# A change to a kernel

A Trainium2 kernel in Tile for eight cores. Each change is traced through the code before it is run; then its result is given, and at the end why.

## The reference

~~~python
import numpy as np
import jax
import jax.numpy as jnp
def _softmax(x, axis=-1):
    return jax.nn.softmax(x, axis=axis)
def _gelu(x):
    return jax.nn.gelu(x, approximate=True)
def _silu(x):
    return jax.nn.silu(x)
def _sigmoid(x):
    return jax.nn.sigmoid(x)
def _layernorm(x, axis=-1, eps=1e-05):
    m = jnp.mean(x, axis=axis, keepdims=True)
    v = jnp.var(x, axis=axis, keepdims=True)
    return (x - m) / jnp.sqrt(v + eps)
def _scatter_add(tgt, idx, src, axis=0):
    return tgt.at[idx].add(src)
def _segment_sum(src, seg, n):
    return jax.ops.segment_sum(src, seg, n)
kernel_name = 'mk_vit_tower_d1_tok_img256_r4_f80869'
def setup_float32(seed: int=0):
    np.random.seed(seed)
    _w = jnp.asarray
    def _rec_inputs():
        import jax
        import jax.numpy as jnp
        _rk = jax.random.key(0)
        x = 7.22013e-05 + 1.00017 * jax.random.normal(jax.random.fold_in(_rk, 1), (16, 1, 224, 224), jnp.float32)
        return x
    x = _rec_inputs()
    def _L0_tok_setup():
        import jax, jax.numpy as jnp
        import numpy as np
        P = 8
        C = 1
        D = 64
        key = jax.random.key(0)
        k1, k2, k3 = jax.random.split(key, 3)
        x = jax.random.normal(k1, (128, C, 64, 64), dtype=jnp.float32)
        patch_dim = P * P * C
        bound = 1.0 / np.sqrt(patch_dim)
        W = jax.random.uniform(k2, (D, patch_dim), dtype=jnp.float32, minval=-bound, maxval=bound)
        b = jax.random.uniform(k3, (D,), dtype=jnp.float32, minval=-bound, maxval=bound)
        return {'x': x, 'W': W, 'b': b}
    _L0_tok_all = _L0_tok_setup()
    _L0_tok_in = {k: v for k, v in _L0_tok_all.items() if k in ('W', 'b')}
    del _L0_tok_all
    def _L0_attn_setup():
        import jax, jax.numpy as jnp
        import numpy as np
        SEQ, BATCH, IN, HID = (512, 64, 64, 64)
        key = jax.random.key(0)
        k1, k2, k3, k4, k5 = jax.random.split(key, 5)
        s = 1.0 / np.sqrt(HID)
        return {'x_in': jax.random.normal(k1, (SEQ, BATCH, IN), dtype=jnp.float32), 'W_ih': jax.random.uniform(k2, (HID, IN), jnp.float32, -s, s), 'W_hh': jax.random.uniform(k3, (HID, HID), jnp.float32, -s, s), 'b_ih': jax.random.uniform(k4, (HID,), jnp.float32, -s, s), 'b_hh': jax.random.uniform(k5, (HID,), jnp.float32, -s, s)}
    _L0_attn_all = _L0_attn_setup()
    _L0_attn_in = {k: v for k, v in _L0_attn_all.items() if k in ('W_ih', 'W_hh', 'b_ih', 'b_hh')}
    del _L0_attn_all
    def _L0_ffn_setup():
        import jax, jax.numpy as jnp
        import numpy as np
        B, S, H, F, E, K = (8, 1024, 64, 128, 16, 2)
        EPS = 1e-05
        key = jax.random.key(0)
        ks = jax.random.split(key, 9)
        sc = 0.02
        return {'x': jax.random.normal(ks[0], (B, S, H), dtype=jnp.float32), 'gate_w': jax.random.normal(ks[1], (H, E), dtype=jnp.float32) * sc, 'gate_b': jnp.zeros((E,), dtype=jnp.float32), 'w1': jax.random.normal(ks[2], (E, H, F), dtype=jnp.float32) * sc, 'b1': jnp.zeros((E, F), dtype=jnp.float32), 'w2': jax.random.normal(ks[3], (E, F, H), dtype=jnp.float32) * sc, 'b2': jnp.zeros((E, H), dtype=jnp.float32), 'gamma': jnp.ones((H,), dtype=jnp.float32), 'beta': jnp.zeros((H,), dtype=jnp.float32)}
    _L0_ffn_all = _L0_ffn_setup()
    _L0_ffn_in = {k: v for k, v in _L0_ffn_all.items() if k in ('gate_w', 'gate_b', 'w1', 'b1', 'w2', 'b2', 'gamma', 'beta')}
    del _L0_ffn_all
    return {'x': x, 'L0_tok_W': _L0_tok_in['W'], 'L0_tok_b': _L0_tok_in['b'], 'L0_attn_W_ih': _L0_attn_in['W_ih'], 'L0_attn_W_hh': _L0_attn_in['W_hh'], 'L0_attn_b_ih': _L0_attn_in['b_ih'], 'L0_attn_b_hh': _L0_attn_in['b_hh'], 'L0_ffn_gate_w': _L0_ffn_in['gate_w'], 'L0_ffn_gate_b': _L0_ffn_in['gate_b'], 'L0_ffn_w1': _L0_ffn_in['w1'], 'L0_ffn_b1': _L0_ffn_in['b1'], 'L0_ffn_w2': _L0_ffn_in['w2'], 'L0_ffn_b2': _L0_ffn_in['b2'], 'L0_ffn_gamma': _L0_ffn_in['gamma'], 'L0_ffn_beta': _L0_ffn_in['beta']}
def reference_float32(x, L0_tok_W, L0_tok_b, L0_attn_W_ih, L0_attn_W_hh, L0_attn_b_ih, L0_attn_b_hh, L0_ffn_gate_w, L0_ffn_gate_b, L0_ffn_w1, L0_ffn_b1, L0_ffn_w2, L0_ffn_b2, L0_ffn_gamma, L0_ffn_beta):
    import jax
    import jax.numpy as jnp
    def _L0_tok_ref(x, W, b):
        import jax, jax.numpy as jnp
        import numpy as np
        P = 8
        C = 1
        D = 64
        B, c, h, w = x.shape
        p = P
        xp = x.reshape(B, c, h // p, p, w // p, p)
        xp = jnp.transpose(xp, (0, 2, 4, 3, 5, 1))
        xp = xp.reshape(B, h // p * (w // p), p * p * c)
        return jnp.einsum('bnk,dk->bnd', xp, W) + b
    def _L0_attn_ref(x_in, W_ih, W_hh, b_ih, b_hh):
        import jax, jax.numpy as jnp
        import numpy as np
        SEQ, BATCH, IN, HID = (512, 64, 64, 64)
        xp = jnp.einsum('tbi,hi->tbh', x_in, W_ih) + b_ih + b_hh
        h0 = jnp.zeros((x_in.shape[1], W_hh.shape[0]), dtype=x_in.dtype)
        def step(h, xp_t):
            h_new = jnp.tanh(xp_t + h @ W_hh.T)
            return (h_new, h_new)
        _, hiddens = jax.lax.scan(step, h0, xp)
        return hiddens
    def _L0_ffn_ref(x, gate_w, gate_b, w1, b1, w2, b2, gamma, beta):
        import jax, jax.numpy as jnp
        import numpy as np
        B, S, H, F, E, K = (8, 1024, 64, 128, 16, 2)
        EPS = 1e-05
        gate_logits = x @ gate_w + gate_b
        topk_vals, topk_idx = jax.lax.top_k(gate_logits, K)
        topk_w = jax.nn.softmax(topk_vals, axis=-1)
        h = jax.nn.relu(jnp.einsum('bsh,ehf->bsef', x, w1) + b1)
        expert_out = jnp.einsum('bsef,efh->bseh', h, w2) + b2
        sel = jnp.take_along_axis(expert_out, topk_idx[:, :, :, None], axis=2)
        moe = jnp.sum(topk_w[..., None] * sel, axis=2)
        y = x + moe
        mu = jnp.mean(y, axis=-1, keepdims=True)
        var = jnp.var(y, axis=-1, keepdims=True)
        return (y - mu) / jnp.sqrt(var + EPS) * gamma + beta
    h = _L0_tok_ref(x, L0_tok_W, L0_tok_b)
    h = h + _L0_attn_ref(_layernorm(h, axis=-1), L0_attn_W_ih, L0_attn_W_hh, L0_attn_b_ih, L0_attn_b_hh)
    h = h + _L0_ffn_ref(_layernorm(h, axis=-1), L0_ffn_gate_w, L0_ffn_gate_b, L0_ffn_w1, L0_ffn_b1, L0_ffn_w2, L0_ffn_b2, L0_ffn_gamma, L0_ffn_beta)
    return h
_drawn_inputs = setup_float32
def setup_float32(seed=0):
    import zlib
    import numpy as np
    out = dict(_drawn_inputs(seed))
    spreads = {'L0_ffn_gate_b': (0.0, 0.1),
     'L0_ffn_b1': (0.0, 0.8),
     'L0_ffn_b2': (0.0, 0.1),
     'L0_ffn_gamma': (1.0, 0.2),
     'L0_ffn_beta': (0.0, 0.1)}
    factors = {'L0_ffn_w1': 6.298, 'L0_ffn_w2': 4.721}
    for name, (base, spread) in spreads.items():
        noise = np.random.default_rng([zlib.crc32(name.encode()), seed]).standard_normal(out[name].shape)
        drawn = base * np.exp(spread * noise) if base else spread * noise
        out[name] = jnp.asarray(drawn.astype(out[name].dtype))
    for name, factor in factors.items():
        out[name] = (out[name] * factor).astype(out[name].dtype)
    return out
def setup_inputs():
    return {k: jnp.asarray(v).astype(jnp.bfloat16) for k, v in setup_float32(0).items()}
def reference(**inputs):
    out = reference_float32(**{k: v.astype(jnp.float32) for k, v in inputs.items()})
    return jax.tree.map(lambda v: v.astype(jnp.bfloat16), out)
~~~

## The kernel

This version passes the check below. Parts that the changes do not touch are left out, as marked.

~~~python
from contextlib import ExitStack
import ml_dtypes
import numpy as np
import concourse.bass as bass
from concourse import mybir
F32 = mybir.dt.float32
BF16 = mybir.dt.bfloat16
F16 = mybir.dt.float16
ACTF = mybir.ActivationFunctionType
ALU = mybir.AluOpType
PSUM = bass.MemoryType.PSUM
T, E = 16, 16
CH = [(0, 4), (4, 4), (8, 4), (12, 4)]
EPS = 1e-5
def input_shard_spec():
    return {"x": (None, None, ("core_a", "core_b"), "hbm")}
def _constants():
    q = np.zeros((64, 64), np.float64)
    for m in range(63):
        q[m, : m + 1] = 1.0
        q[m, m + 1] = -(m + 1)
        q[m] /= np.sqrt((m + 1) * (m + 2))
# ... lines 23 to 35 left out
        c[s, 5, :64] = np.eye(64)
        c[s, 5, 64:] = np.eye(64)
    return c.reshape(128, 768).astype(np.float16)
def _selectors():
    c = np.zeros((68, 17, 128), np.float16)
    for j in range(2):
        for e in range(17):
            c[17 * j + e, e, 64 * j : 64 * j + 63] = 1.0
            c[34 + 17 * j + e, e, 64 * j + 63] = 1.0
    return c.reshape(68, 17 * 128)
class Planner:
    TAIL = dict(PE=0.18, ACT=0.14, DVE=0.13, POOL=0.08, SP=0.0)
    def __init__(self):
        self.ops = []
        self.done = {}
        self.slots = dict(z=4, m=2, y0=1, y1=1)
    def ready(self, **at):
        self.done.update(at)
    def op(self, name, pri, eng, fn, after="", take=(), give=(), tail=None):
        self.ops.append((pri, len(self.ops), name, eng, fn, after.split(), take, give, tail))
    def awaited(self, e, pri, now, end):
        for o in self.todo:
            if o[0] > pri - 1.5:
                return False
            if e in o[3] and len(o[3]) == 1:
                t = max([self.done.get(a, 1e9) for a in o[5]], default=0.0)
                if now < t < end - 0.05:
                    return True
        return False
    def run(self):
        todo = sorted(self.ops, key=lambda o: o[:2])
        self.todo = todo
        free = dict.fromkeys(self.TAIL, 0.0)
        events = []
        now, order = 0.0, []
        while todo:
            for e in [e for e in events if e[0] <= now]:
                events.remove(e)
                for tag in e[1]:
                    self.slots[tag] += 1
            started, held = False, set()
            for o in todo:
                pri, _, name, eng, fn, after, take, give, tail = o
                if any(self.done.get(a, 1e9) > now for a in after):
                    continue
                if held & set(take) or any(self.slots[t] < take.count(t) for t in take):
                    held |= set(take)
                    continue
                idle = [e for e in eng if free[e] <= now and not self.awaited(e, pri, now, now + eng[e])]
                if not idle:
                    continue
                e = min(idle, key=lambda x: eng[x])
                for t in take:
                    self.slots[t] -= 1
                free[e] = now + eng[e]
                end = free[e] + (self.TAIL[e] if tail is None else tail)
                self.done[name] = end
                if give:
                    events.append((end, give))
                todo.remove(o)
                self.todo = todo
                order.append(o)
                fn(e)
                started = True
                break
            if not started:
                later = [t for t in list(free.values()) + list(self.done.values()) + [e[0] for e in events] if t > now]
                assert later, [o[2] for o in todo][:20]
                now = min(later)
def kernel(tc, ins, outs):
    with tc.manual_schedule():
        _body(tc, ins, outs)
def _body(tc, ins, outs):
    nc = tc.nc
    out = outs[0]
    PE, ACT, DVE, POOL, SP = nc.tensor, nc.scalar, nc.vector, nc.gpsimd, nc.sync
    ENG = dict(ACT=ACT, DVE=DVE, POOL=POOL)
# ... lines 113 to 117 left out
    with ExitStack() as ctx:
        pool = ctx.enter_context(tc.tile_pool(name="sb", bufs=1))
        wk = ctx.enter_context(tc.tile_pool(name="wk", bufs=2))
        ps = ctx.enter_context(tc.tile_pool(name="ps", bufs=1, space=PSUM))
        dp = ctx.enter_context(tc.tile_pool(name="dp", bufs=1, space=bass.MemoryType.DRAM))
        def sb(shape, dt, name):
            return pool.tile(shape, dt, name=name)
        def bank(name, tag, shape=(128, 512), dt=F32):
            return ps.tile(list(shape), dt, name=name, tag=tag, bufs=dict(z=4, m=2).get(tag, 1))
        def mm(o, lhsT, rhs, start, stop):
            PE.matmul(o, lhsT=lhsT, rhs=rhs, start=start, stop=stop, skip_group_check=True)
        def mm1(o, lhsT, rhs):
            PE.matmul(o, lhsT=lhsT, rhs=rhs, start=True, stop=True)
        xin = sb([112, 8, 112], BF16, "xin")
        identb = sb([128, 128], BF16, "identb")
        cstA = sb([128, 3, 128], F16, "cstA")
        cstB = sb([128, 3, 128], F16, "cstB")
        sel = sb([68, 17, 128], F16, "sel")
        W = sb([64, 2, 64], BF16, "W")
        Wih = sb([64, 64], BF16, "Wih")
        Whh = sb([64, 2, 64], BF16, "Whh")
        bcol = sb([65, 1], BF16, "bcol")
        bhc = sb([128, 1], BF16, "bhc")
        boc = sb([128, 1], BF16, "boc")
        gamb = sb([128, 1], BF16, "gamb")
        w1r = sb([65, 16, 128], BF16, "w1r")
        gwr = sb([64, 16], BF16, "gwr")
        gbr = sb([98, 16], BF16, "gbr")
        w2r = sb([128, 16, 64], BF16, "w2r")
        b2r = sb([128, 2, 64], BF16, "b2r")
        def two(name):
            return ins[name][:, :].unsqueeze(1).broadcast_to([64, 2, 64])
        def col(name):
            return ins[name][:].unsqueeze(1)
        dum = sb([1, 2], F32, "dum")
        nhalf = sb([98, 4], F32, "nhalf")
        WqB = sb([128, 128], F16, "WqB")
        WTB = sb([128, 128], BF16, "WTB")
        WhhB = sb([128, 128], BF16, "WhhB")
        WihB = sb([128, 128], F16, "WihB")
        gqB = sb([128, 32], F16, "gqB")
        GG = [sb([98, 2, 128], F16, f"GG{k}") for k in range(2)]
        c3 = cdram[:, :].rearrange("p (s c) -> p s c", s=6)
        SP.dma_start(out=xin[:], in_=ins["x"][:, 0].rearrange("t (i p) w -> (t i) p w", p=8))
        ACT.dma_start(out=cstA[:], in_=c3[:, 0:3])
        DVE.memset(dum[:, 0:1], 0.0)
        ACT.activation(out=dum[:, 1:2], in_=dum[:, 0:1], func=ACTF.Tanh)
        SP.dma_start(out=W[:], in_=two("L0_tok_W"))
        for t_ in (WqB, WihB, WhhB, WTB, gqB, b2r):
            DVE.memset(t_[:], 0.0)
        DVE.memset(bcol[64:65, :], 1.0)
        POOL.dma_start(out=bcol[0:64, :], in_=col("L0_tok_b"))
        SP.dma_start(out=Wih[:], in_=ins["L0_attn_W_ih"][:, :])
        SP.dma_start(out=Whh[:], in_=two("L0_attn_W_hh"))
        POOL.dma_start(out=bhc[0:64, :], in_=col("L0_attn_b_ih"))
        POOL.dma_start(out=bhc[64:128, :], in_=col("L0_attn_b_hh"))
        SP.dma_start(out=w1r[0:64], in_=ins["L0_ffn_w1"].rearrange("e h f -> h e f"))
        SP.dma_start(out=w1r[64:65], in_=ins["L0_ffn_b1"][:, :].unsqueeze(0))
        SP.dma_start(out=cstB[:], in_=c3[:, 3:6])
        SP.dma_start(out=w2r[:], in_=ins["L0_ffn_w2"].rearrange("e f h -> f e h"))
        SP.dma_start(out=gwr[:], in_=ins["L0_ffn_gate_w"][:, :])
        SP.dma_start(out=gbr[:], in_=ins["L0_ffn_gate_b"][:].unsqueeze(0).broadcast_to([98, 16]))
        SP.dma_start(out=sel[:], in_=sdram[:, :].rearrange("p (s c) -> p s c", s=17))
        SP.dma_start(out=b2r[34:50, 0, :], in_=ins["L0_ffn_b2"][:, :])
        SP.dma_start(out=b2r[51:67, 1, :], in_=ins["L0_ffn_b2"][:, :])
        for j in (0, 64):
            SP.dma_start(out=gamb[j : j + 64, :], in_=col("L0_ffn_gamma"))
        SP.dma_start(out=boc[0:64, :], in_=col("L0_ffn_beta"))
        SP.dma_start(out=boc[64:128, :], in_=col("L0_tok_b"))
        SP.dma_start(out=identb[:], in_=idram[:, :])
        POOL.memset(nhalf[:], -0.5)
        for k in range(2):
            POOL.memset(GG[k][:], 0.0)
            POOL.memset(GG[k][:, :, 50:51], 1.0)
            POOL.memset(GG[k][:, :, 67:68], 1.0)
        C1, IDH = cstA[:, 0, :], cstA[:, 1, :]
        V12, V3 = cstA[:, 2, 0:2], cstA[:, 2, 2:4]
        QTB, QB, DUP = cstB[:, 0, :], cstB[:, 1, :], cstB[:, 2, :]
        Wd = W[:].rearrange("d a k -> d (a k)")
        Whd = Whh[:].rearrange("d a k -> d (a k)")
        def cp(e, out, in_):
            (ACT.copy if e == "ACT" else ENG[e].tensor_copy)(out=out, in_=in_)
        EITHER = lambda n: dict(ACT=0.055 + n / 1200, DVE=0.066 + n / 960)
        S = {}
        def blk_ops(name, pri, dst, src, after, w=64, give=()):
            for j in range(2):
                op(
                    f"{name}{j}", pri, EITHER(w),
                    lambda e, j=j: cp(e, dst[64 * j : 64 * j + 64, w * j : w * j + w], src()[64 * j : 64 * j + 64]),
                    after + (f" {name}0" if j else ""), give=give if j else (),
                )
        plan.ready(
            xin=2.85, cstA=3.2, W=3.3, bcol=3.2, bhc=4.0, Wih=3.8, Whh=4.4, w1r=6.1, cstB=6.4, w2r=7.9,
            gwr=8.0, gbr=8.1, sel=9.2, b2r=9.2, gamb=10.2, boc=11.4, identb=11.9,
        )
        xp = sb([112, 7, 2, 8, 8], BF16, "xp")
        xT = sb([128, T, 7, 7], BF16, "xT")
        ihT = sb([64, 64], BF16, "ihT")
        for a in range(2):
            op(f"xp{a}", 0, dict(DVE=0.185), lambda e, a=a: DVE.tensor_copy(
                out=xp[:, :, a],
                in_=xin[:].rearrange("n p (j a q) -> n j a p q", a=2, q=8)[:, :, a],
            ), "xin")
        def wq(e):
            S["wq"] = bank("wq", "y0")
            mm1(S["wq"][:, 0:64], Wd, C1[0:64, 0:64])
        op("wq", 0, dict(PE=0.054), wq, "W cstA", ["y0"])
        blk_ops("WqB", 0, WqB, lambda: S["wq"][:, 0:64], "wq", give=["y0"])
        def transposes(h):
            j0, j1 = ((0, 4), (4, 7))[h]
            def fn(e):
                S["xt", h] = bank(f"xt{h}", "z", (128, 4, 112))
                for j in range(j0, j1):
                    mm1(
                        S["xt", h][:, j - j0, :], xp[:, j].rearrange("n a p q -> n (a p q)"),
                        IDH[0:112, 0:112],
                    )
            op(f"tr{h}", 0, dict(PE=0.094 * (j1 - j0)), fn, "xp0 xp1 cstA", ["z"])
        def xT_copy(h, t0, t1, eng, pri):
            j0, j1 = ((0, 4), (4, 7))[h]
            op(
                f"xT{h}{t0}", pri, {k: v for k, v in EITHER(7 * (t1 - t0) * (j1 - j0)).items() if k in eng},
                lambda e: cp(
                    e, xT[:, t0:t1, :, j0:j1].rearrange("k t i j -> k (t i) j"),
                    S["xt", h][:, 0 : j1 - j0, 7 * t0 : 7 * t1].rearrange("k j n -> k n j"),
                ),
                f"tr{h}" + (f" xT{h}0" if t0 else ""), give=["z"] if t0 else [],
            )
        for h in range(2):
# ... lines 247 to 249 left out
        def wi(e):
            S["wi"] = bank("wi", "y1")
            mm1(S["wi"][0:64, 0:64], Wih[:], IDH[0:64, 0:64])
            mm1(S["wi"][:, 64:128], Whd, IDH[0:64, 0:64])
        def wh(e):
            S["wh"] = bank("wh", "z")
            mm1(S["wh"][:, 0:64], C1[0:64, :], ihT[:])
        op("wi", 3, dict(PE=0.11), wi, "Wih Whh cstA", ["y1"])
        op("ihT", 3, EITHER(64), lambda e: cp(e, ihT[:], S["wi"][0:64, 0:64]), "wi")
        blk_ops("WhhB", 4, WhhB, lambda: S["wi"][:, 64:128], "wi ihT", give=["y1"])
        op("wh", 3, dict(PE=0.054), wh, "ihT", ["z"])
        blk_ops("WihB", 3, WihB, lambda: S["wh"][:, 0:64], "wh", give=["z"])
        def xTs(t0, n):
            return xT[:, t0 : t0 + n].rearrange("k t i j -> k (t i j)")
        def var_mm(sq, var_w, v_ps, n):
            for k in range(n):
                mm1(v_ps[:, 2 * k : 2 * k + 2], sq[:, 98 * k : 98 * k + 98], var_w)
        def eps_add(v_ps, n, name):
            vs = wk.tile([98, 2 * n], F32, name=f"vs{name}", tag=f"vs{n}")
            DVE.tensor_scalar(out=vs[:], in0=v_ps, scalar1=EPS, scalar2=None, op0=ALU.add)
            return vs
        def rsqrt(vs, n, name, dt):
            rs = wk.tile([98, 2 * n], dt, name=f"rs{name}", tag=f"rs{n}{dt}")
            POOL.tensor_tensor(out=rs[:], in0=vs[:], in1=nhalf[:, 0 : 2 * n], op=ALU.pow)
            return rs
        def spread(rs, b_ps, n):
            for k in range(n):
                for j in range(2):
                    mm1(
                        b_ps[64 * j : 64 * j + 64, 98 * k : 98 * k + 98],
                        rs[:, 2 * k + j : 2 * k + j + 1].broadcast_to([98, 64]), IDH[0:98, 0:98],
                    )
        u1 = [sb([128, 196], F16, f"u1_{g}") for g in range(4)]
        def bias_q(o, n):
            return (o, C1[0:65, :], bcol[:].broadcast_to([65, n]))
        def ln1(g):
            def h_mm(e):
                S["h", g] = bank(f"h{g}", "z", (128, 196))
                mm(*bias_q(S["h", g][:], 196), True, False)
                mm(S["h", g][:], WqB[:], xTs(4 * g, 4), False, True)
            def square(e):
                S["sq", g] = wk.tile([128, 196], BF16, name=f"sqa{g}", tag=f"sqa{g}", bufs=1)
                ACT.activation(out=S["sq", g][:], in_=S["h", g][:], func=ACTF.Square)
            def v1_copy(e):
                S["v1", g] = wk.tile([128, 196], F32, name=f"v1_{g}", tag=f"v1_{g}", bufs=1)
                cp(e, S["v1", g][:], S["h", g][:])
            def var(e):
                S["vb", g] = bank(f"vb{g}", "m")
                var_mm(S["sq", g], V12, S["vb", g][0:98, 0:4], 2)
            def eps(e):
                S["vs", g] = eps_add(S["vb", g][0:98, 0:4], 2, f"a{g}")
            def pw(e):
                S["rs", g] = rsqrt(S["vs", g], 2, f"a{g}", F16)
            def spr(e):
                S["sp", g] = bank(f"sp{g}", "z", (128, 196))
                spread(S["rs", g], S["sp", g], 2)
            def mul(e):
                DVE.tensor_tensor(out=u1[g][:], in0=S["v1", g][:], in1=S["sp", g][:], op=ALU.mult)
            def x_bias(e):
                S["rnn", g // 2] = bank(f"rnn{g // 2}", ("m", "y0")[g // 2], (128, 8, 49))
                mm(
                    S["rnn", g // 2][:].rearrange("k t n -> k (t n)"), DUP,
                    bhc[:].broadcast_to([128, 392]), True, False,
                )
            def x_part(e):
                dst = S["rnn", g // 2][:, 4 * (g % 2) : 4 * (g % 2) + 4].rearrange("k t n -> k (t n)")
                mm(dst, WihB[:], u1[g][:], False, False)
# ... lines 317 to 330 left out
        R = [sb([128, n, 49], F16, f"R{c}") for c, (t0, n) in enumerate(CH)]
# ... lines 332 to 334 left out
            def step(e):
                c, tl = where[t - 1]
                mm(dst(), WhhB[:], R[c][:, tl, :], False, True)
            def tanh(e):
                c, tl = where[t]
                ACT.activation(out=R[c][:, tl, :], in_=dst(), func=ACTF.Tanh)
# ... lines 341 to 356 left out
        b2h = sb([128, 128], F16, "b2h")
        gamf = sb([128, 1], F32, "gamf")
        def w1_prep(k):
            def m_(e):
                S["w1", k] = bank(f"w1p{k}", "z")
                mm1(S["w1", k][:], C1[0:65, :], w1r[:, 4 * k : 4 * k + 4, :].rearrange("h e f -> h (e f)"))
            def c_(e):
                w1d = w1q[:, 4 * k : 4 * k + 4, :].rearrange("h e f -> h (e f)")
                if e == "DVE":
                    DVE.tensor_scalar(out=w1d, in0=S["w1", k][:], scalar1=0.5, scalar2=None, op0=ALU.mult)
                else:
                    ACT.mul(out=w1d, in_=S["w1", k][:], mul=0.5)
            op(f"w1m{k}", 12 + 0.5 * k, dict(PE=0.43), m_, "w1r", ["z"])
            op(f"w1q{k}", 12 + 0.5 * k, EITHER(512), c_, f"w1m{k}", give=["z"])
        for k in range(4):
            w1_prep(k)
        def gqm(e):
            S["gq"] = bank("gqp", "z")
            mm1(S["gq"][:, 0:16], C1[0:64, :], gwr[:])
        op("gqm", 9, dict(PE=0.03), gqm, "gwr", ["z"])
        blk_ops("gqB", 9, gqB, lambda: S["gq"][:, 0:16], "gqm", 16, give=["z"])
        op("gbf", 9, dict(POOL=0.18), lambda e: POOL.tensor_copy(
            out=gbf[:], in_=gbr[:].unsqueeze(1).broadcast_to([98, 4, 16])), "gbr")
        def center(dst, src, s_, m_, a, b, name, pri, after):
            n = b - a
            op(f"{name}a", pri, dict(DVE=0.07 + n * 0.067), lambda e: DVE.reduce_sum(
                out=s_[:, a:b], in_=src[:, a:b], axis=mybir.AxisListType.X), after)
            op(f"{name}b", pri, dict(POOL=0.2), lambda e: POOL.tensor_scalar(
                out=m_[:, a:b], in0=s_[:, a:b], scalar1=1.0 / 64, scalar2=None, op0=ALU.mult), f"{name}a")
            op(f"{name}c", pri, dict(POOL=0.1 + n * 0.115), lambda e: POOL.tensor_tensor(
                out=dst[:, a:b], in0=src[:, a:b],
                in1=m_[:, a:b].unsqueeze(2).broadcast_to([128, n, 64]), op=ALU.subtract), f"{name}b")
# ... lines 389 to 391 left out
        op("b2h", 17, dict(POOL=0.49), lambda e: POOL.tensor_scalar(
            out=b2h[:], in0=b2c[:].rearrange("k a h -> k (a h)"), scalar1=0.5, scalar2=None, op0=ALU.mult),
            "b2c")
        op("gamf", 18, dict(POOL=0.12), lambda e: POOL.tensor_copy(out=gamf[:], in_=gamb[:]), "gamb")
        def wtm(e):
            S["wt"] = bank("wtp", "z")
            mm1(S["wt"][:, 0:64], Wd, IDH[0:64, 0:64])
        op("wtm", 17, dict(PE=0.054), wtm, "r7", ["z"])
        blk_ops("WTB", 17, WTB, lambda: S["wt"][:, 0:64], "wtm", give=["z"])
        v16 = [sb([128, 49 * n], F16, f"v16_{c}") for c, (t0, n) in enumerate(CH)]
        gT = [sb([128, 49 * n], F16, f"gT{c}") for c, (t0, n) in enumerate(CH)]
        gB, gdr = {}, {}
        for c, (t0, n) in enumerate(CH):
            if c:
                gB[c] = sb([128, 17, 49 * n], F16, f"gB{c}")
                gdr[c] = dp.tile([68, 49 * n], F16, name=f"gdr{c}")
        def gate(c, p):
            t0, n = CH[c]
            cw, nk = 49 * n, n // 2
            G = 2 * nk
            L = {}
# ... lines 413 to 415 left out
            def q_mm(e):
                L["q"] = bank(f"q{c}", "m")
                L["qp"], L["vp"] = L["q"][:, 0:cw], L["q"][0:98, 200 : 200 + G]
                mm(*bias_q(L["qp"], cw), True, False)
                mm(L["qp"], WqB[:], xTs(t0, n), False, False)
                mm(L["qp"], QTB, R[c][:].rearrange("k t n -> k (t n)"), False, True)
            def v_copy(e):
                cp(e, v16[c][:], L["qp"])
            def square(e):
                L["sq"] = wk.tile([128, cw], BF16, name=f"sqb{c}", tag="sqb")
                ENG[e].tensor_tensor(out=L["sq"][:], in0=v16[c][:], in1=v16[c][:], op=ALU.mult)
            def logits(e):
                for k in range(nk):
                    mm1(
                        L["q"][0:98, 256 + 32 * k : 288 + 32 * k], v16[c][:, 98 * k : 98 * k + 98],
                        gqB[:],
                    )
            def var(e):
                var_mm(L["sq"], V12, L["vp"], nk)
            def eps(e):
                L["vs"] = eps_add(L["vp"], nk, f"b{c}")
            def pw(e):
                L["rs"] = rsqrt(L["vs"], nk, f"b{c}", F32)
                L["rs4"] = L["rs"][:].rearrange("n (k a) -> n k a", k=nk)
            def rs_col(e):
                POOL.tensor_copy(out=sc[:, :, :, 16], in_=L["rs4"])
            def scale(e):
                L["lr"] = wk.tile([98, G, 16], F32, name=f"lr{c}", tag="lr")
                DVE.tensor_tensor(
                    out=L["lr"][:],
                    in0=L["q"][0:98, 256 : 256 + 16 * G].rearrange("n (g e) -> n g e", g=G),
                    in1=L["rs"][:].unsqueeze(2).broadcast_to([98, G, 16]), op=ALU.mult,
                )
            def bias(e):
                L["lg"] = wk.tile([98, G, 16], F32, name=f"lg{c}", tag="lg")
                ENG[e].tensor_tensor(out=L["lg"][:], in0=L["lr"][:], in1=gbf[:, 0:G], op=ALU.add)
            def top(e):
                L["mx"] = wk.tile([98, G, 8], F32, name=f"mx{c}", tag="mx")
                for k in range(G):
                    DVE.max(out=L["mx"][:, k, :], in_=L["lg"][:, k, :])
            def mean(e):
                L["sm"] = wk.tile([98, G], F32, name=f"sm{c}", tag="sm")
                ENG[e].tensor_tensor(
                    out=L["sm"][:], in0=L["mx"][:, :, 0], in1=L["mx"][:, :, 1], op=ALU.add
                )
            def mask(e):
                L["mk"] = wk.tile([98, G, 16], F32, name=f"mk{c}", tag="mk")
                DVE.tensor_tensor(
                    out=L["mk"][:], in0=L["lg"][:],
                    in1=L["mx"][:, :, 1:2].broadcast_to([98, G, 16]), op=ALU.is_ge,
                )
            def diff(e):
                L["dl"] = wk.tile([98, G, 16], F32, name=f"dl{c}", tag="dl")
                DVE.scalar_tensor_tensor(
                    out=L["dl"][:], in0=L["sm"][:].unsqueeze(2).broadcast_to([98, G, 16]),
                    scalar=-0.5, in1=L["lg"][:], op0=ALU.mult, op1=ALU.add,
                )
            def tanh(e):
                L["th"] = wk.tile([98, G, 16], F32, name=f"th{c}", tag="th")
                ACT.activation(out=L["th"][:], in_=L["dl"][:], func=ACTF.Tanh)
            def plain(e):
                for a in range(2):
                    DVE.scalar_tensor_tensor(
                        out=gp[:, :, a, 0:16],
                        in0=L["th"][:].rearrange("n (k a) e -> n k a e", a=2)[:, :, a, :],
                        scalar=1.0, in1=L["mk"][:].rearrange("n (k a) e -> n k a e", a=2)[:, :, a, :],
                        op0=ALU.add, op1=ALU.mult,
                    )
            def scaled(e):
                ENG[e].tensor_tensor(
                    out=sc[:, :, :, 0:16], in0=gp[:, :, :, 0:16],
                    in1=L["rs4"].unsqueeze(3).broadcast_to([98, nk, 2, 16]), op=ALU.mult,
                )
            def trans(e):
                L["t"] = bank(f"t{c}", "m", (128, cw))
                for k in range(nk):
                    mm1(L["t"][:, 98 * k : 98 * k + 98], gg[:, k, :], IDH[0:98, 0:98])
            def g_copy(e):
                cp(e, gT[c][:], L["t"][:])
            def put(e):
                SP.dma_start(out=gdr[c][:], in_=gT[c][0:68, :])
            def get(e):
                for d0, d1, r0 in ((0, 63, 0), (63, 64, 34)):
                    for j in range(2):
                        SP.dma_start(
                            out=gB[c][64 * j + d0 : 64 * j + d1].rearrange("p e n -> p (e n)"),
                            in_=gdr[c][r0 + 17 * j : r0 + 17 * j + 17, :].rearrange("e n -> (e n)")
                            .unsqueeze(0).broadcast_to([d1 - d0, 17 * cw]),
                        )
            DP = (lambda d, pl: dict(DVE=d)) if c == 0 else (lambda d, pl: dict(DVE=d, POOL=pl))
            f = n / 4
            N = lambda s: f"{s}{c}"
# ... lines 508 to 515 left out
            op(N("rc"), p + 0.1, dict(POOL=0.126), rs_col, N("p") + (f" tt{c - 2}" if c > 1 else ""))
            op(N("sc"), p, dict(DVE=0.135), scale, N("p"), give=["m"])
            op(N("bi"), p, DP(0.135, 0.275), bias, N("sc") + " gbf")
            op(N("tp"), p, dict(DVE=0.085 * G), top, N("bi"))
# ... lines 520 to 522 left out
            op(N("th"), p, dict(ACT=0.147), tanh, N("df"))
            op(N("pl"), p, dict(DVE=0.204), plain, N("th") + " " + N("mk") + (f" tt{c - 2}" if c > 1 else ""))
            op(N("sd"), p, DP(0.135, 0.25), scaled, N("pl"))
            op(N("tt"), p, dict(PE=0.17), trans, N("sd") + " " + N("rc"), ["m"])
            op(N("gT"), p, EITHER(cw), g_copy, N("tt"), give=["m"])
            if c:
                op(N("put"), p, dict(SP=0.4), put, N("gT"), tail=1.7)
                op(N("get"), p, dict(SP=1.6), get, N("put"), tail=3.4)
        def moe(c, p0, P):
            t0, n = CH[c]
            cw = 49 * n
            ge = 392 // cw
            NG = 16 // ge
            L = {}
            def xs_alloc(e):
                L["xs"] = wk.tile([128, 17, cw], F16, name=f"xs{c}", tag=f"xs{n}")
            def spread_gates(e, e0, ne):
                L["gb", e0] = bank(f"gb{c}_{e0}", "z", (128, ge, cw))
                for i in range(ne):
                    mm1(L["gb", e0][:, i], sel[:, e0 + i, :], gT[c][0:68, :])
            def xs_psum(e, e0, ne):
                b_ = L["gb", e0]
                DVE.tensor_tensor(
                    out=L["xs"][:, e0 : e0 + ne, :],
                    in0=v16[c][:].unsqueeze(1).broadcast_to([128, ne, cw]), in1=b_[:, 0:ne], op=ALU.mult,
                )
            def xs_sbuf(e, e0, ne):
                DVE.tensor_tensor(
                    out=L["xs"][:, e0 : e0 + ne, :],
                    in0=v16[c][:].unsqueeze(1).broadcast_to([128, ne, cw]),
                    in1=gB[c][:, e0 : e0 + ne, :], op=ALU.mult,
                )
            def first(e, p):
                L["z", p] = [bank(f"z{c}_{p}_{j}", "z", (128, ge, cw)) for j in range(2)]
                for el in range(ge):
                    x = ge * p + el
                    for j in range(2):
                        for f in range(2):
                            mm(
                                L["z", p][j][64 * f : 64 * f + 64, el],
                                w1q[64 * j : 64 * j + 64, x, 64 * f : 64 * f + 64],
                                L["xs"][64 * j : 64 * j + 64, x, :], True, True,
                            )
            def evac(e, p, j):
                h_ = wk.tile([128, ge * cw], BF16, name=f"h{c}_{p}_{j}", tag="h", bufs=16)
                L["h", p, j] = h_
                hd = h_[:].rearrange("f (e n) -> f e n", e=ge)
                if e == "DVE":
                    DVE.tensor_relu(out=hd, in_=L["z", p][j][:])
                else:
                    ACT.activation(out=hd, in_=L["z", p][j][:], func=ACTF.Relu)
            def second(e, p):
                if p == 0:
                    L["y"] = [bank(f"y{c}_{r}", f"y{r}", (128, cw)) for r in range(2)]
                for el in range(ge):
                    x = ge * p + el
                    for j in range(2):
                        for r in range(2):
                            mm(
                                L["y"][r][64 * j : 64 * j + 64, :],
                                w2c[64 * r : 64 * r + 64, x, :],
                                L["h", p, j][64 * r : 64 * r + 64, el * cw : (el + 1) * cw],
                                x == 0, x == 15 and r == 1,
                            )
            def rest(e):
                mm(L["y"][0][:], b2h[:], gT[c][:], False, False)
                mm(L["y"][0][:], QB, L["xs"][:, 16, :], False, True)
            N = lambda s, *a: f"{s}{c}" + "".join(f"_{x}" for x in a)
            sem = 392 / 1200
            for p in range(NG):
                ne = ge if p < NG - 1 or c == 0 else ge + 1
                pr = p0 + p * P
                if c == 0:
                    op(N("gb", p), pr - 1.0, dict(PE=sem), lambda e, p=p: spread_gates(e, ge * p, ge), N("gT") + " sel", ["z"])
                    op(N("xs", p), pr - 1.0, dict(DVE=0.477), lambda e, p=p: (xs_alloc(e) if p == 0 else None, xs_psum(e, ge * p, ge)), N("gb", p), give=["z"])
                else:
                    op(N("xs", p), pr - 1.5, dict(DVE=0.07 + 0.102 * ne * n / 4), lambda e, p=p, ne=ne: (xs_alloc(e) if p == 0 else None, xs_sbuf(e, ge * p, ne)),
                       N("get") + " " + N("v") + (f" rest{c - 2}" if c > 1 else ""))
                op(N("f", p), pr, dict(PE=sem), lambda e, p=p: first(e, p), N("xs", p) + f" w1q{(ge * p) // 4}" + (" " + N("f", p - 1) if p else ""), ["z", "z"])
                for j in range(2):
                    op(N("h", p, j), pr + 0.3, EITHER(392), lambda e, p=p, j=j: evac(e, p, j), N("f", p) + (f" s_{c - 1}_{p}" if c else ""), give=["z"])
                op(N("s_", p), pr + 1.0, dict(PE=sem), lambda e, p=p: second(e, p),
                   N("h", p, 0) + " " + N("h", p, 1) + f" w2{(ge * p) // 4}c" + (" " + N("s_", p - 1) if p else ""), ["y0", "y1"] if p == 0 else [])
            pe = p0 + NG * P
            if c == 0:
                op(N("gb", "u"), pe - 1.0, dict(PE=sem / 2), lambda e: spread_gates(e, 16, 1), N("gT") + " sel", ["z"])
                op(N("xs", "u"), pe - 1.0, dict(DVE=0.27), lambda e: xs_psum(e, 16, 1), N("gb", "u") + " " + N("xs", 0), give=["z"])
            op(N("rest"), pe + 1.0, dict(PE=0.33), rest, N("s_", NG - 1) + " b2h " + (N("xs", "u") if c == 0 else N("xs", NG - 1)))
            return L
        mine = [sb([98, n // 2, 128], BF16, f"mine{c}") for c, (t0, n) in enumerate(CH)]
        recv = [sb([7 * n, 8, 896], BF16, f"recv{c}") for c, (t0, n) in enumerate(CH)]
        def finish(c, p, M, cc):
            t0, n = CH[c]
            cw, nk = 49 * n, n // 2
            L = {}
            def res(e):
                L["b"] = bank(f"ob{c}", "m")
                L["hr"], L["vp"] = L["b"][:, 256 : 256 + cw], L["b"][0:98, 200 : 200 + 2 * nk]
                mm(L["hr"], DUP, boc[:].broadcast_to([128, cw]), True, False)
                mm(L["hr"], WTB[:], xTs(t0, n), False, False)
                mm(L["hr"], IDH, R[c][:].rearrange("k t n -> k (t n)"), False, True)
            def half(e):
                L["y1"] = wk.tile([128, cw], F32, name=f"y1_{c}", tag="y1")
                cp(e, L["y1"][:], M["y"][1][:])
            def total(e):
                L["yy"] = wk.tile([128, cw], F32, name=f"yy{c}", tag="yy")
                DVE.tensor_tensor(out=L["yy"][:], in0=L["y1"][:], in1=M["y"][0][:], op=ALU.add)
            def square(e):
                L["sq"] = wk.tile([128, cw], BF16, name=f"sqc{c}", tag="sqc")
                if e == "ACT":
                    ACT.activation(out=L["sq"][:], in_=L["yy"][:], func=ACTF.Square)
                else:
                    DVE.tensor_tensor(out=L["sq"][:], in0=L["yy"][:], in1=L["yy"][:], op=ALU.mult)
            def var(e):
                var_mm(L["sq"], V3, L["vp"], nk)
            def eps(e):
                L["vs"] = eps_add(L["vp"], nk, f"c{c}")
            def pw(e):
                L["rs"] = rsqrt(L["vs"], nk, f"c{c}", F16)
            def spr(e):
                spread(L["rs"], L["b"][:, 0:cw], nk)
            def norm(e):
                L["t1"] = wk.tile([128, cw], F32, name=f"t1{c}", tag="t1")
                DVE.scalar_tensor_tensor(
                    out=L["t1"][:], in0=L["yy"][:], scalar=gamf[:, 0:1], in1=L["b"][:, 0:cw],
                    op0=ALU.mult, op1=ALU.mult,
                )
            def add(e):
                L["o"] = wk.tile([128, cw], BF16, name=f"o{c}", tag="o")
                DVE.tensor_tensor(out=L["o"][:], in0=L["t1"][:], in1=L["hr"], op=ALU.add)
            def trans(e):
                L["op"] = bank(f"op{c}", "m", (98, nk, 128), BF16)
                for k in range(nk):
                    PE.transpose(L["op"][:, k, :], L["o"][:, 98 * k : 98 * k + 98], identb[:])
            def m_copy(e):
                cp(e, mine[c][:], L["op"][:])
            def send(e):
                L["inc"] = 0
                for k in range(nk):
                    L["inc"] += cc.remote_dma_broadcast_einops(
                        recv[c][14 * k : 14 * k + 14], mine[c][:, k, :], remote_sem=cc.sems[c],
                        repeat="R (p j) f -> S p R (j f)", sizes={"j": 7},
                    )
            def store(e):
                cc.wait_inc(cc.sems[c], L["inc"], acquire=[recv[c][:]])
                for k in range(nk):
                    for tl in range(2):
                        SP.dma_start(
                            out=out[t0 + 2 * k + tl].rearrange("(a i b j) d -> i a (b j d)", a=4, i=7, b=2),
                            in_=recv[c][14 * k + 7 * tl : 14 * k + 7 * tl + 7].rearrange("i (a b) f -> i a (b f)", a=4),
                        )
            N = lambda s: f"{s}{c}"
            f = n / 4
            last = t0 + n - 1
            near = f"s_{c}_{16 // (392 // cw) - 2}"
            op(N("res"), p - 0.5, dict(PE=0.5 * f), res, f"r{last} boc cstB WTB1 {near}", ["m"])
            op(N("hf"), p, EITHER(cw), half, N("rest"), give=["y1"])
            op(N("to"), p, dict(DVE=0.273), total, N("hf"), give=["y0"])
            op(N("sq"), p, dict(ACT=0.257, DVE=0.28), square, N("to"))
            op(N("vc"), p, dict(PE=0.1), var, N("sq") + " " + N("res"))
            op(N("ec"), p, dict(DVE=0.069), eps, N("vc"))
            op(N("pc"), p, dict(POOL=0.34 + 0.64 * f), pw, N("ec"))
            op(N("spr"), p, dict(PE=0.33 * f), spr, N("pc"))
            op(N("no"), p, dict(DVE=0.333), norm, N("spr") + " gamf")
            op(N("ad"), p, dict(DVE=0.273), add, N("no"), give=["m"])
            op(N("to_"), p, dict(PE=0.15), trans, N("ad") + " identb", ["m"])
            op(N("mc"), p, EITHER(256 * f), m_copy, N("to_"), give=["m"])
            op(N("send"), p, dict(POOL=0.2), send, N("mc"), tail=3.5)
            op(N("st"), p, dict(SP=0.57 * n), store, N("send"))
        with tc.collective(
            replica_groups=[list(range(8))], shared_outs=[r[:] for r in recv], sems=len(CH)
        ) as cc:
            P = 0.75
            tm = 16.5
            for c, (t0, n) in enumerate(CH):
                NG = 16 // (392 // (49 * n))
                gate(c, (4, 13, 18, 24)[c])
                M = moe(c, tm, P)
                tm += NG * P
                finish(c, 0 if c == len(CH) - 1 else tm + 4, M, cc)
            plan.run()
~~~

## The check

Each version is built for the chip and then run in the instruction-level simulator with its race detector on. The run must end, and the outputs must be finite and agree with the reference within bounds. A version can fail by a data race, a semaphore race, a deadlock, NaN or inf, wrong values, a read of memory that it has not written, or a refusal by the build. The simulator fills memory that was never written with NaN and refuses most reads of bytes that still belong to an earlier tile. Tile gives a tile its slot at its first write; tiles of one tag take their slots in the order in which the code first writes them, while other ready work may be reordered; a deadlock over slots is found when the kernel is built.

## Change 1, to the kernel above

~~~diff
--- before.py
+++ after.py
@@ -45,6 +45,7 @@
     return c.reshape(68, 17 * 128)
 class Planner:
     TAIL = dict(PE=0.18, ACT=0.14, DVE=0.13, POOL=0.08, SP=0.0)
+    BIAS = dict(ACT=0.0, DVE=0.25, POOL=0.3)
     def __init__(self):
         self.ops = []
         self.done = {}
@@ -74,6 +75,7 @@
                 for tag in e[1]:
                     self.slots[tag] += 1
             started, held = False, set()
+            vfree = {e: max(t, now) for e, t in free.items()}
             for o in todo:
                 pri, _, name, eng, fn, after, take, give, tail = o
                 if any(self.done.get(a, 1e9) > now for a in after):
@@ -81,10 +83,11 @@
                 if held & set(take) or any(self.slots[t] < take.count(t) for t in take):
                     held |= set(take)
                     continue
-                idle = [e for e in eng if free[e] <= now and not self.awaited(e, pri, now, now + eng[e])]
-                if not idle:
+                e = min(eng, key=lambda x: vfree[x] + eng[x] + (self.BIAS[x] if len(eng) > 1 else 0))
+                if vfree[e] > now or self.awaited(e, pri, now, now + eng[e]):
+                    vfree[e] += eng[e]
+                    held |= set(take)
                     continue
-                e = min(idle, key=lambda x: eng[x])
                 for t in take:
                     self.slots[t] -= 1
                 free[e] = now + eng[e]
@@ -138,6 +141,7 @@
         Whh = sb([64, 2, 64], BF16, "Whh")
         bcol = sb([65, 1], BF16, "bcol")
         bhc = sb([128, 1], BF16, "bhc")
+        gamr = sb([98, 64], BF16, "gamr")
         boc = sb([128, 1], BF16, "boc")
         gamb = sb([128, 1], BF16, "gamb")
         w1r = sb([65, 16, 128], BF16, "w1r")
@@ -184,6 +188,7 @@
             SP.dma_start(out=gamb[j : j + 64, :], in_=col("L0_ffn_gamma"))
         SP.dma_start(out=boc[0:64, :], in_=col("L0_ffn_beta"))
         SP.dma_start(out=boc[64:128, :], in_=col("L0_tok_b"))
+        SP.dma_start(out=gamr[:], in_=ins["L0_ffn_gamma"][:].unsqueeze(0).broadcast_to([98, 64]))
         SP.dma_start(out=identb[:], in_=idram[:, :])
         POOL.memset(nhalf[:], -0.5)
         for k in range(2):
@@ -208,7 +213,7 @@
                 )
         plan.ready(
             xin=2.85, cstA=3.2, W=3.3, bcol=3.2, bhc=4.0, Wih=3.8, Whh=4.4, w1r=6.1, cstB=6.4, w2r=7.9,
-            gwr=8.0, gbr=8.1, sel=9.2, b2r=9.2, gamb=10.2, boc=11.4, identb=11.9,
+            gwr=8.0, gbr=8.1, sel=9.2, b2r=9.2, gamb=10.2, boc=11.4, identb=12.3, gamr=11.9,
         )
         xp = sb([112, 7, 2, 8, 8], BF16, "xp")
         xT = sb([128, T, 7, 7], BF16, "xT")
@@ -607,7 +612,7 @@
             if c == 0:
                 op(N("gb", "u"), pe - 1.0, dict(PE=sem / 2), lambda e: spread_gates(e, 16, 1), N("gT") + " sel", ["z"])
                 op(N("xs", "u"), pe - 1.0, dict(DVE=0.27), lambda e: xs_psum(e, 16, 1), N("gb", "u") + " " + N("xs", 0), give=["z"])
-            op(N("rest"), pe + 1.0, dict(PE=0.33), rest, N("s_", NG - 1) + " b2h " + (N("xs", "u") if c == 0 else N("xs", NG - 1)))
+            if c < len(CH) - 1: op(N("rest"), pe + 1.0, dict(PE=0.33), rest, N("s_", NG - 1) + " b2h " + (N("xs", "u") if c == 0 else N("xs", NG - 1)))
             return L
         mine = [sb([98, n // 2, 128], BF16, f"mine{c}") for c, (t0, n) in enumerate(CH)]
         recv = [sb([7 * n, 8, 896], BF16, f"recv{c}") for c, (t0, n) in enumerate(CH)]
@@ -689,8 +694,97 @@
             op(N("mc"), p, EITHER(256 * f), m_copy, N("to_"), give=["m"])
             op(N("send"), p, dict(POOL=0.2), send, N("mc"), tail=3.5)
             op(N("st"), p, dict(SP=0.57 * n), store, N("send"))
+        def finish_last(c, p, M, cc):
+            t0, n = CH[c]
+            cw, nk = 49 * n, n // 2
+            L = {}
+            def rest(e):
+                L["b"] = bank(f"ob{c}", "m")
+                L["y"] = L["b"][0:98, 0 : 128 * nk]
+                L["hr"] = L["b"][0:98, 256 : 256 + 128 * nk]
+                for k in range(nk):
+                    o, s_ = slice(128 * k, 128 * k + 128), slice(98 * k, 98 * k + 98)
+                    mm(L["hr"][:, o], boc[:].broadcast_to([128, 98]), DUP, True, False)
+                    mm(L["hr"][:, o], xTs(t0, n)[:, s_], WTB[:], False, False)
+                    mm(L["hr"][:, o], R[c][:].rearrange("k t n -> k (t n)")[:, s_], IDH, False, True)
+                    mm(L["y"][:, o], M["xs"][:, 16, s_], QB, True, False)
+                    mm(L["y"][:, o], gT[c][:, s_], b2h[:], False, False)
+            def half(e, r):
+                L["yh", r] = wk.tile([128, cw], F16, name=f"yh{c}_{r}", tag=f"yh{r}", bufs=1)
+                cp(e, L["yh", r][:], M["y"][r][:])
+            def turn(e):
+                for r in (1, 0):
+                    for k in range(nk):
+                        mm(
+                            L["y"][:, 128 * k : 128 * k + 128], L["yh", r][:, 98 * k : 98 * k + 98], IDH,
+                            False, r == 0,
+                        )
+            def square(e, k):
+                L["sq", k] = wk.tile([98, 128], F32, name=f"sqd{c}_{k}", tag=f"sqd{k}", bufs=1)
+                ACT.activation(
+                    out=L["sq", k][:], in_=L["y"][:, 128 * k : 128 * k + 128], func=ACTF.Square, scale=0.125
+                )
+            def sums(e, k):
+                if k == 0:
+                    L["vs"] = wk.tile([98, 2 * nk], F32, name=f"vsd{c}", tag="vsd", bufs=1)
+                DVE.reduce_sum(
+                    out=L["vs"][:, 2 * k : 2 * k + 2], in_=L["sq", k][:].rearrange("n (j d) -> n j d", j=2),
+                    axis=mybir.AxisListType.X,
+                )
+            def pw(e):
+                ve = wk.tile([98, 2 * nk], F32, name=f"ved{c}", tag="ved", bufs=1)
+                POOL.tensor_scalar(out=ve[:], in0=L["vs"][:], scalar1=EPS, scalar2=None, op0=ALU.add)
+                L["rs"] = rsqrt(ve, nk, f"d{c}", F32)
+            def gam(e):
+                L["yg"] = wk.tile([98, nk, 2, 64], F32, name=f"yg{c}", tag="yg", bufs=1)
+                DVE.tensor_tensor(
+                    out=L["yg"][:].rearrange("n k j d -> n (k j) d"),
+                    in0=L["y"].rearrange("n (k d) -> n k d", d=64),
+                    in1=gamr[:].unsqueeze(1).broadcast_to([98, 2 * nk, 64]), op=ALU.mult,
+                )
+            def norm(e, k):
+                L["t1", k] = wk.tile([98, 2, 64], F32, name=f"t1d{c}_{k}", tag=f"t1d{k}", bufs=1)
+                DVE.tensor_tensor(
+                    out=L["t1", k][:], in0=L["yg"][:, k],
+                    in1=L["rs"][:, 2 * k : 2 * k + 2].unsqueeze(2).broadcast_to([98, 2, 64]), op=ALU.mult,
+                )
+            def add(e, k):
+                DVE.tensor_tensor(
+                    out=mine[c][:, k, :], in0=L["t1", k][:].rearrange("n j d -> n (j d)"),
+                    in1=L["hr"][:, 128 * k : 128 * k + 128], op=ALU.add,
+                )
+            def send(e, k):
+                L["inc", k] = cc.remote_dma_broadcast_einops(
+                    recv[c][14 * k : 14 * k + 14], mine[c][:, k, :], remote_sem=cc.sems[c + k],
+                    repeat="R (p j) f -> S p R (j f)", sizes={"j": 7},
+                )
+            def store(e, k):
+                cc.wait_inc(cc.sems[c + k], L["inc", k], acquire=[recv[c][14 * k : 14 * k + 14]])
+                for tl in range(2):
+                    SP.dma_start(
+                        out=out[t0 + 2 * k + tl].rearrange("(a i b j) d -> i a (b j d)", a=4, i=7, b=2),
+                        in_=recv[c][14 * k + 7 * tl : 14 * k + 7 * tl + 7].rearrange("i (a b) f -> i a (b f)", a=4),
+                    )
+            N = lambda s, k="": f"{s}{c}{k}"
+            last = t0 + n - 1
+            NG = 16 // (392 // cw)
+            near = f"s_{c}_{NG - 3}"
+            op(N("rest"), p, dict(PE=0.33 * nk), rest, f"r{last} boc cstB WTB1 b2h {near} xs{c}_{NG - 1}", ["m"])
+            op(N("ya"), p, dict(ACT=0.214), lambda e: half(e, 1), N("s_") + f"_{NG - 1}", give=["y1"])
+            op(N("yb"), p, dict(DVE=0.273), lambda e: half(e, 0), N("s_") + f"_{NG - 1}", give=["y0"])
+            op(N("tu"), p, dict(PE=0.14 * nk), turn, N("ya") + " " + N("yb") + " " + N("rest"))
+            for k in range(nk):
+                op(N("sq", k), p, dict(ACT=0.16), lambda e, k=k: square(e, k), N("tu"))
+                op(N("su", k), p, dict(DVE=0.2), lambda e, k=k: sums(e, k), N("sq", k))
+            op(N("pd"), p, dict(POOL=0.18 + 0.34 + 0.32 * nk), pw, " ".join(N("su", k) for k in range(nk)))
+            op(N("gm"), p + 0.1, dict(DVE=0.066 + 0.133 * nk), gam, N("tu") + " gamr " + N("su", nk - 1))
+            for k in range(nk):
+                op(N("no", k), p + 0.01 * k, dict(DVE=0.2), lambda e, k=k: norm(e, k), N("gm") + " " + N("pd"))
+                op(N("ad", k), p + 0.02, dict(DVE=0.2), lambda e, k=k: add(e, k), N("no", k))
+                op(N("send", k), p, dict(POOL=0.2), lambda e, k=k: send(e, k), N("ad", k), tail=3.0)
+                op(N("st", k), p, dict(SP=1.2), lambda e, k=k: store(e, k), N("send", k))
         with tc.collective(
-            replica_groups=[list(range(8))], shared_outs=[r[:] for r in recv], sems=len(CH)
+            replica_groups=[list(range(8))], shared_outs=[r[:] for r in recv], sems=len(CH) + CH[-1][1] // 2 - 1
         ) as cc:
             P = 0.75
             tm = 16.5
@@ -699,5 +793,5 @@
                 gate(c, (4, 13, 18, 24)[c])
                 M = moe(c, tm, P)
                 tm += NG * P
-                finish(c, 0 if c == len(CH) - 1 else tm + 4, M, cc)
+                (finish_last(c, 0, M, cc) if c == len(CH) - 1 else finish(c, tm + 4, M, cc))
             plan.run()
~~~

### Trace

1. Hunks, in order.
 - `BIAS`, `vfree` and the new engine choice alter only the build-time order and the engine of multi-engine ops.
 - `gamr` [98, 64] BF16 is new, with one SP DMA, and `plan.ready` gains it.
 - `moe` drops the op `rest` for the last chunk, c = 3.
 - `finish_last` is new. One "m" bank `ob3` holds `y` (columns 0..255) and `hr` (256..511) on partitions 0..97. New wk tags are yh0/1, sqd0/1, vsd, ved, yg and t1d0/1. Semaphores used are `cc.sems[c + k]`.
 - `sems` becomes `len(CH) + CH[-1][1] // 2 - 1`.
 - The driver calls `finish_last` for c = 3.

2. Planner. Can the new selection stall or raise? `BIAS[x] if len(eng) > 1 else 0` never looks up PE or SP, since those appear only alone. The first ready op in a scan has `vfree[e] = max(free, now)`. It starts unless the engine is really busy or `awaited` returns true, and both leave some time greater than `now`, so `later` is non-empty. Entries held later in the scan are rebuilt on the next pass. EITHER ops can move between ACT and DVE, and both branches exist in `evac`, `square`, `c_` and `cp`. No stall arises here.

3. "m" slots. `rest3` takes one of two "m" and no op gives it back. Chunks 0..2 can still run: `res` takes the other, `ad` gives it, and `to_` then takes it until `mc`. Each holder releases without needing a second slot at once, so one remaining bank suffices. `gate` of chunk 3 precedes `rest3`, because `rest3` needs `xs3_7`, which follows `get3`. Nothing is allocated in "m" after chunk 3's bank that must reuse it. No cycle is visible.

4. Semaphores. c = 3, n = 4, nk = 2, so indices are 3 and 4. `sems` = 4 + 2 - 1 = 5, giving indices 0..4. Chunks 0..2 use 0..2. Each of 3 and 4 gets one broadcast and one wait with `L["inc", k]`. Rows `recv[3][0:14]` and `[14:28]` are disjoint; the store for k = 0 reads 0..6 and 7..13, for k = 1 reads 14..20 and 21..27. The wait matches the rows read.

5. Operands. `boc` broadcast [128, 98] against `DUP` [128, 128] gives [98, 128], the transpose of the old product. `xTs[:, s_]` with `WTB`, R with `IDH`, xs with `QB`, `gT` with `b2h`, and `yh` with `IDH` likewise give [98, 128]. `gam` reads one PSUM input plus `gamr`; `add` reads `t1` in SBUF plus `hr`; `norm` reads SBUF only. The POOL ops read SBUF only. `gamr` is written by its DMA before `gam`. All are legal by the Trainium skill's PSUM page (one PSUM tensor input on VectorE, none on GpSimd).

6. Names at use. `near` is `s_3_5` with NG = 8, which exists. `M["xs"][:, 16]` is written by `xs3_7`, where ne = 3 covers experts 14, 15 and column 16, and `rest3` waits for `xs3_7`. `M["y"]` is set by `second` at p = 0, and `ya`, `yb` wait on `s_3_7`. `y0` loses its final stop=True because the old `rest` carried it; the Trainium skill's PSUM page says `last_mm` has no observable effect, and `mm` passes `skip_group_check=True`. That costs nothing.

7. Variance. `square` uses scale 0.125, so the squares are y²/64, and summing 64 of them gives the mean square; `EPS` is then added and the power -0.5 taken. This assumes centered y, as the earlier `finish` also subtracts no mean. The arithmetic agrees.

8. Accumulation in `ob3`. Question: do the partial sums in `y` survive until `turn`? All matmuls write partitions 0..97 of one bank, so all four quadrants. By the Trainium skill's PSUM page, a matmul with the first flag clears the written bits of the whole 2 KiB bank on the quadrants touched, and a later matmul without the flag overwrites where the bit is clear.
 The loop of `rest`, by hand:
 - k = 0: `hr[0:128]` start True, then two accumulating matmuls: complete. `y[0:128]` with `QB`, start True: clears the bank, sets bits on columns 0..127. `y[0:128]` with `b2h`, start False: adds. So y₀ = xs16·QB + gT·b2h, bits set.
 - k = 1: `mm(L["hr"][:, o], boc[:].broadcast_to([128, 98]), DUP, True, False)` on columns 384..511: start True clears the bank's bits, those of columns 0..127 included. Its two followers add. `y[128:256]` start True clears again and sets only columns 128..255. `b2h` adds there.
 After `rest`: data of y₀ intact, its bits clear; y₁ intact, its bits set. Both `hr` groups are finished, so their cleared bits do no harm.

9. `turn`, first trips. Between `rest` and `turn`, no matmul writes this bank.
 - r = 1, k = 0: `mm(L["y"][:, 0:128], yh1, IDH, False, False)`: bits clear, so it overwrites xs16·QB + gT·b2h with the half sum of `y1`, and sets bits.
 - r = 1, k = 1: bits set, adds properly.
 - r = 0, k = 0: adds to the half sum. r = 0, k = 1: adds.
 Result: k = 1 is right; for k = 0 the `rest` contribution is lost.

10. Does anything restore it? The removed op `rest` for c = 3 was the only other place that added `QB`·xs16 and `b2h` for this chunk, and the diff removes it with `if c < len(CH) - 1`. `hr` holds only `boc`, `WTB` and R terms, added after normalisation. So for images t = 12 and 13 (k = 0) the FFN layernorm acts on the expert sum alone, without its x residual and without b2. The residual is a unit-variance normalised vector, so the loss is large. Those values are finite: the variance of the expert sum is nonzero and `EPS` is added.

11. Other bank users: ACT `square` and DVE `gam` both read `ob3`; Tile orders same-bank pairs of two engines. `rsqrt` reuses tag `rs2` F32 with two slots; the earlier owners in `gate` are read before `scaled`/`rs_col` of their chunks end, and Tile waits for the release. Neither yields an earlier failure.

12. Weighing: planner, slots, semaphores and operand rules close. The cleared bits of y₀ follow from the fixed order of matmuls on one engine, so the loss is certain on every schedule, with no NaN or race. The forecast is a run that ends with finite outputs wrong for two of the sixteen images.

Verdict before the run: it gives wrong values (chance of passing: 5 in 100).

### Result

The version gave wrong values.

~~~text
AssertionError: relative error 2.076968e-01 > 2e-2
assert 0.2076968337474106 < 0.02
~~~

## Trying a fix

Steps 8 to 10 found it. The relative error 2.076968e-01 against the bound 2e-2 fits chunk 3's k = 0 half losing its `QB` and `b2h` terms. A repair must clear `ob3` once, before every sum there, so both `y` groups stay open with set bits until `turn`.

~~~diff
--- before.py
+++ after.py
@@ -705,8 +705,8 @@
                 for k in range(nk):
                     o, s_ = slice(128 * k, 128 * k + 128), slice(98 * k, 98 * k + 98)
-                    mm(L["hr"][:, o], boc[:].broadcast_to([128, 98]), DUP, True, False)
+                    mm(L["hr"][:, o], boc[:].broadcast_to([128, 98]), DUP, k == 0, False)
                     mm(L["hr"][:, o], xTs(t0, n)[:, s_], WTB[:], False, False)
                     mm(L["hr"][:, o], R[c][:].rearrange("k t n -> k (t n)")[:, s_], IDH, False, True)
-                    mm(L["y"][:, o], M["xs"][:, 16, s_], QB, True, False)
+                    mm(L["y"][:, o], M["xs"][:, 16, s_], QB, False, False)
                     mm(L["y"][:, o], gT[c][:, s_], b2h[:], False, False)
             def half(e, r):
~~~

The first matmul clears the bank in all four quadrants. The other three column ranges are disjoint, so each first write finds clear bits and overwrites; later ones add, `turn` included. Operands, slots and order stay as they were. The risk is a start flag needed per range, though `skip_group_check=True` is passed, or a numeric slip hidden by the large error. Both look small beside the certain loss removed. Chance of passing: 93 in 100.

The patched version passed the check.

The pass confirms that one start flag in `ob3` suffices for all four column ranges; its two changed lines were not tested apart, and the patched version was not run on a chip. By the rule both are needed: a start left on either the `hr` or the `y` sum of k = 1 would still clear the bits of `y` for k = 0. The patch cures the fault and gives up no part of the change. "A repair must clear `ob3` once" is too strong: both `hr` groups could each start and finish first, then `y` for k = 0 start and k = 1 go unflagged.

## Why change 1 failed

The deciding rule is in the Trainium skill's PSUM page: a matmul with the first flag clears the written bits, not the data, over the whole bank in the quadrants written. It is measured on trn2, so a chip would lose the same terms, silently. Before the change the expert sums had the banks of `y0` and `y1` to themselves, and in `finish` the later starts, by `var_mm` and `spread`, came only after `hr` was complete.

The trace in hindsight. The forecast was right. Steps 8 and 9 decided it, and they hold: the clear by the k = 1 starts, then the overwrite by the first `turn` matmul for k = 0.

Recounted: NG = 16 // (392 // 196) = 8, `near` is `s_3_5`, `xs3_7` covers 14, 15 and 16, and semaphores are 5. Step 7's centred y rests on constants left out, and step 3's release of the "m" slots on a schedule not printed. The first result settles that the version built and ran to a comparison, so no deadlock stopped it; the patched version keeps the same slots and semaphores and passed. It also leaves the last chunk's `y0` sum without a stop flag, as step 6 allowed. The trace named no second fault, and the runs showed none.

To carry over. When several accumulation groups share one PSUM bank, whether one op or several issue them, list each start flag in issue order and check that none falls between a group's first and last matmul in the same bank and quadrants.
